# A change to a kernel

A Trainium2 kernel in raw Bass. Each change is traced through the code before it is run; then its result is given, and at the end why.

## The inputs

From the reference program:

~~~python
kernel_name = 'mk_seq_postln_d1_jaxref_r4_91b065'
~~~

The reference program's inputs, by name, type and shape:

~~~text
L0_attn_hidden_states: float32 [8, 1024, 256]
L0_attn_Wq: float32 [256, 256]
L0_attn_bq: float32 [256]
L0_attn_Wk: float32 [256, 256]
L0_attn_bk: float32 [256]
L0_attn_Wv: float32 [256, 256]
L0_attn_bv: float32 [256]
L0_attn_Wo: float32 [256, 256]
L0_attn_bo: float32 [256]
L0_ffn_ln1_g: float32 [256]
L0_ffn_ln1_b: float32 [256]
L0_ffn_w1: float32 [1024, 256]
L0_ffn_b1: float32 [1024]
L0_ffn_ln2_g: float32 [1024]
L0_ffn_ln2_b: float32 [1024]
L0_ffn_w2: float32 [256, 1024]
L0_ffn_b2: float32 [256]
~~~

## The kernel

This version passes the check below.

~~~python
from contextlib import ExitStack
import concourse.bass as bass
from concourse import mybir
F32 = mybir.dt.float32
F32R = mybir.dt.float32r
ALU = mybir.AluOpType
ACT = mybir.ActivationFunctionType
AX = mybir.AxisListType
P = 128
ATTN_EPS = 1e-6
LN_EPS = 1e-5
SCALE_FLOOR = 1e-5
class Uses:
    def __init__(self, first, bank, banks):
        self.first, self.bank, self.banks, self.k = first, bank, banks, 0
    def take(self):
        k = self.k
        self.k += 1
        return self.first + k, (self.bank + k) % self.banks
class Half:
    def __init__(self, n, lap=0):
        self.n, self.lap, self.par = n, lap, n % 2
    def at(self, per_half, k=0):
        return per_half * self.n + k + 2 * per_half * self.lap
    def ahead(self, d):
        return Half(self.n + d, self.lap)
def block_kernel(nc, x, Wq, bq, Wk, bk, Wv, bv, Wo, bo, ln1_g, ln1_b, w1, b1, ln2_g, ln2_b, w2, b2, out):
    B, S, E = x.shape
    HID = w1.shape[0]
    HEADS = 16
    HD = E // HEADS
    TOK = 512
    NH = B * S // TOK
    NT = TOK // P
    EC = E // P
    HC = HID // P
    HB = P // HD
    AW = P + HB
    VW = P + 4
    assert S == 2 * TOK and EC == 2 and HC == 8 and NT == 4 and NH % 2 == 0 and NH >= 6
    T_PRO, M_PRO, F_PRO = 21, 2 * NT, 2 * EC
    T_AT, M_AT, F_AT = [T_PRO], [M_PRO], [F_PRO]
    for n in range(NH + 1):
        near, late = n < NH - 2, n >= 1
        T_AT.append(T_AT[n] + EC * near + NT + NT * late + 2 * EC * (n < NH) + NT)
        M_AT.append(M_AT[n] + NT * near + NT + NT * late)
        F_AT.append(F_AT[n] + EC * near + HC)
    T_PER, M_PER, F_PER = T_AT[3] - T_AT[2], M_AT[3] - M_AT[2], F_AT[3] - F_AT[2]
    assert (2 * T_PER) % 3 == 0 and M_PER % 2 == 0 and F_PER % 2 == 0
    def t_uses(h):
        return Uses(T_AT[h.n] + 2 * T_PER * h.lap, T_AT[h.n] % 3, 3)
    def m_uses(h):
        return Uses(M_AT[h.n] + 2 * M_PER * h.lap, M_AT[h.n] % 2, 2)
    def f_uses(h):
        return Uses(F_AT[h.n] + 2 * F_PER * h.lap, F_AT[h.n] % 2, 2)
    def after(eng, sem, count):
        if not isinstance(count, int) or count > 0:
            eng.wait_ge(sem, count)
    x_v = x.rearrange("b s e -> (b s) e").rearrange("(n p t) e -> p n t e", p=P, t=NT)
    out_v = out.rearrange("b s e -> (b s) e").rearrange("(n p t) e -> p n t e", p=P, t=NT)
    with ExitStack() as ctx:
        def sb(name, shape, dt=F32):
            return ctx.enter_context(nc.sbuf_tensor(name, shape, dt))
        def sem(name):
            return ctx.enter_context(nc.semaphore(name))
        T = [ctx.enter_context(nc.psum_tensor(f"T{i}", [P, 512], F32)) for i in range(3)]
        M = [ctx.enter_context(nc.psum_tensor(f"M{i}", [P, 512], F32)) for i in range(2)]
        F = [ctx.enter_context(nc.psum_tensor(f"F{i}", [P, 512], F32)) for i in range(2)]
        state = ctx.enter_context(nc.psum_tensor("state", [P, 512], F32))
        ident = sb("ident", [P, P])
        ones = sb("ones", [P, P])
        ones_r = sb("ones_r", [1, P], F32R)
        head_mask = sb("head_mask", [P, HB, HD])
        minus_half = sb("minus_half", [P, 2 * NT])
        wq_hi = sb("wq_hi", [P, EC, E], F32R)
        wq_lo = sb("wq_lo", [P, EC, E], F32R)
        wkv_hi = sb("wkv_hi", [P, EC, 2 * E], F32R)
        wkv_lo = sb("wkv_lo", [P, EC, 2 * E], F32R)
        wo_hi = sb("wo_hi", [P, EC, E], F32R)
        wo_lo = sb("wo_lo", [P, EC, E], F32R)
        w1_t = sb("w1_t", [P, EC, HID], F32R)
        w2_t = sb("w2_t", [P, HC, E], F32R)
        VEC = {"bq": (0, EC), "g1": (EC, EC), "c1": (2 * EC, EC), "b1": (3 * EC, HC),
               "g2": (3 * EC + HC, HC), "c2": (3 * EC + 2 * HC, HC)}
        NV = 3 * EC + 3 * HC
        vec_rows = sb("vec_rows", [NV, P])
        vec = sb("vec", [P, NV])
        bq_plus_1 = sb("bq_plus_1", [P, EC])
        minus_bq = sb("minus_bq", [P, EC])
        gc2 = sb("gc2", [P, HC, 2])
        bk_row = sb("bk_row", [1, E])
        bk_hi = sb("bk_hi", [1, E], F32R)
        bk_lo = sb("bk_lo", [1, E], F32R)
        bv_all = sb("bv_all", [P, E])
        bo_all = sb("bo_all", [P, E])
        b2_all = sb("b2_all", [P, E])
        b1_all = sb("b1_all", [P, HC])
        ce_rows = sb("ce_rows", [2, E])
        pick = sb("pick", [2, 2, P])
        c_all = sb("c_all", [P, E])
        e_all = sb("e_all", [P, E])
        abs_part = sb("abs_part", [P, 2, HC])
        abs_sum = sb("abs_sum", [P, 2])
        mean_abs = sb("mean_abs", [P, 2])
        quant = sb("quant", [P, 2])
        step = sb("step", [P, 2])
        x_in = sb("x_in", [P, 2, NT, E])
        xt_hi = sb("xt_hi", [P, EC, TOK], F32R)
        xt_lo = sb("xt_lo", [P, EC, TOK], F32R)
        q_t = sb("q_t", [P, 2, EC, TOK])
        exp_k = sb("exp_k", [P, 2, E])
        k_sb = sb("k_sb", [P, NT, E])
        v_sb = sb("v_sb", [P, NT, EC, VW])
        k_sum = sb("k_sum", [P, EC, 1])
        kv_raw = sb("kv_raw", [P, EC, P])
        kv = sb("kv", [P, EC, AW])
        den = sb("den", [P, NT, HEADS])
        inv_den = sb("inv_den", [P, NT, HEADS])
        attn = sb("attn", [P, NT, E])
        at_hi = sb("at_hi", [P, EC, TOK], F32R)
        at_lo = sb("at_lo", [P, EC, TOK], F32R)
        x_bo = sb("x_bo", [P, 2, NT, E])
        y1 = sb("y1", [P, NT, E])
        z = sb("z", [P, NT, E])
        exp_q = z[:].rearrange("p t e -> p (t e)").rearrange("p (c s) -> p c s", c=EC)
        ht_hi, ht_lo = at_hi, at_lo
        g = sb("g", [P, HC, TOK])
        g_hi = sb("g_hi", [P, 2, HC, TOK], F32R)
        g_lo = sb("g_lo", [P, 2, HC, TOK], F32R)
        x1_e = sb("x1_e", [P, 2, NT, E])
        y2 = sb("y2", [P, 2, NT, E])
        st1 = sb("st1", [P, NT, 6])
        mv1 = sb("mv1", [P, NT, 2])
        var1 = sb("var1", [P, 2, NT])
        r1 = sb("r1", [P, 2, NT])
        st2 = sb("st2", [P, NT, 2, 6])
        mv2 = sb("mv2", [P, NT, 2])
        var2 = sb("var2", [P, NT])
        minus_mean2 = sb("minus_mean2", [P, NT])
        r2 = sb("r2", [P, NT])
        r2_step = sb("r2_step", [P, NT])
        st3 = sb("st3", [P, NT, 6])
        mv3 = sb("mv3", [P, NT, 2])
        var3 = sb("var3", [P, NT])
        r3 = sb("r3", [P, NT])
        mean_r3 = sb("mean_r3", [P, NT])
        shift3 = sb("shift3", [P, NT])
        minus_ones = sb("minus_ones", [P, NT])
        table = sb("table", [P, 2])
        unused = sb("unused", [P, 4])
        w_raw = [y1, z, attn, y2[:, 0]]
        w1_raw, w2_raw = g[:, 0:4, :], g[:, 4:8, :]
        tern_tmp = x1_e
        x_loaded = [sem("x_loaded_0"), sem("x_loaded_1")]
        w_loaded = [sem(f"w_loaded_{i}") for i in range(4)]
        ffn_loaded = [sem("w1_loaded"), sem("w2_loaded")]
        vec_loaded = sem("vec_loaded")
        rows_loaded = sem("rows_loaded")
        setup_made = sem("setup_made")
        prep = sem("prep")
        w_hi_made = sem("w_hi_made")
        t_filled, t_drained = sem("t_filled"), sem("t_drained")
        m_filled, m_drained = sem("m_filled"), sem("m_drained")
        f_filled = sem("f_filled")
        x_hi_made = sem("x_hi_made")
        relu_q_made = sem("relu_q_made")
        relu_k_made = sem("relu_k_made")
        exp_q_made = sem("exp_q_made")
        q_made = sem("q_made")
        exp_k_made = sem("exp_k_made")
        state_summed = sem("state_summed")
        state_step = sem("state_step")
        kv_made = sem("kv_made")
        attn_step = sem("attn_step")
        a_hi_made = sem("a_hi_made")
        x_bo_made = sem("x_bo_made")
        ln1_step = sem("ln1_step")
        r1_made = sem("r1_made")
        x1_made = sem("x1_made")
        x1_e_made = sem("x1_e_made")
        z_made = sem("z_made")
        h_hi_made = sem("h_hi_made")
        gelu_made = sem("gelu_made")
        g_hi_made = sem("g_hi_made")
        g_odd_made = sem("g_odd_made")
        g_lo_made = sem("g_lo_made")
        ln2_step = sem("ln2_step")
        r2_made = sem("r2_made")
        y2_step = sem("y2_step")
        r3_made = sem("r3_made")
        out_made = sem("out_made")
        out_free = [sem("out_free_0"), sem("out_free_1")]
        def vcol(name, k):
            return vec[:, VEC[name][0] + k:VEC[name][0] + k + 1]
        def f32(ap):
            return ap.bitcast(F32)
        block = ctx.enter_context(nc.Block())
        @block.sync
        def _(sp):
            def load_x(h):
                sp.dma_start(x_in[:, h.par], x_v[:, h.at(1)]).then_inc(x_loaded[h.par], 16)
            load_x(Half(0))
            for i, w in enumerate([Wq, Wk, Wv]):
                dst = w_raw[i][:, 0:EC, :]
                sp.dma_start(dst, w.rearrange("(c p) e -> p c e", p=P)).then_inc(w_loaded[i], 16)
            for name, v in (("bq", bq), ("g1", ln1_g), ("c1", ln1_b), ("b1", b1), ("g2", ln2_g), ("c2", ln2_b)):
                at, n = VEC[name]
                sp.dma_start(vec_rows[at:at + n, :], v.rearrange("(c p) -> c p", p=P)).then_inc(vec_loaded, 16)
            sp.dma_start(bk_row[:], bk.rearrange("(a e) -> a e", a=1)).then_inc(rows_loaded, 16)
            for dst, v in ((bv_all, bv), (bo_all, bo), (b2_all, b2)):
                sp.dma_start(dst[:], v.rearrange("(a e) -> a e", a=1).to_broadcast([P, E])).then_inc(rows_loaded, 16)
            sp.dma_start(w1_raw.rearrange("p a (b e) -> p (a b) e", e=E),
                         w1.rearrange("(j p) e -> p j e", p=P)).then_inc(ffn_loaded[0], 16)
            sp.dma_start(w2_raw.rearrange("p (c a) e -> p c (a e)", c=EC),
                         w2.rearrange("(c p) h -> p c h", p=P)).then_inc(ffn_loaded[1], 16)
            sp.dma_start(w_raw[3][:, 0:EC, :], Wo.rearrange("(c p) e -> p c e", p=P)).then_inc(w_loaded[3], 16)
            load_x(Half(1))
            for n in (0, 1):
                sp.wait_ge(t_filled, X_TURNED[n])
                sp.wait_ge(x_bo_made, n + 1)
                load_x(Half(n + 2))
            def half(h):
                if h.n + 4 < NH:
                    sp.wait_ge(t_filled, T_AT[h.n] + EC + 2 * T_PER * h.lap)
                    sp.wait_ge(x_bo_made, h.at(1, 3))
                    load_x(h.ahead(4))
                if h.n >= 1:
                    store(h.ahead(-1))
            def store(h):
                sp.wait_ge(out_made, h.at(NT, NT))
                sp.dma_start(out_v[:, h.at(1)], y2[:, h.par]).then_inc(out_free[h.par], 16)
            half(Half(0))
            half(Half(1))
            with sp.Fori(0, LAPS - 1) as lap:
                half(Half(2, lap))
                half(Half(3, lap))
            for n in range(2 * LAPS, NH):
                half(Half(n))
            store(Half(NH - 1))
            for par in (0, 1):
                sp.wait_ge(out_free[par], 16 * (NH // 2 + 1))
        @block.gpsimd
        def _(pool):
            pool.memset(ident[:], 0.0).then_inc(setup_made, 1)
            pool.memset(head_mask[:], 1.0).then_inc(setup_made, 1)
            pool.wait_ge(setup_made, 2)
            pool.affine_select(out=ident[:], in_=ident[:], compare_op=ALU.not_equal, fill=1.0, base=0,
                               pattern=[[-1, P]], channel_multiplier=1).then_inc(setup_made, 1)
            pool.affine_select(out=head_mask[:], in_=head_mask[:], compare_op=ALU.is_ge, fill=0.0, base=0,
                               pattern=[[-HD, HB], [0, HD]], channel_multiplier=1).then_inc(setup_made, 1)
            pool.wait_ge(setup_made, 4)
            pool.affine_select(out=head_mask[:], in_=head_mask[:], compare_op=ALU.is_ge, fill=0.0, base=HD - 1,
                               pattern=[[HD, HB], [0, HD]], channel_multiplier=-1).then_inc(setup_made, 1)
            pool.memset(ones[:], 1.0).then_inc(setup_made, 1)
            pool.memset(f32(ones_r[:]), 1.0).then_inc(setup_made, 1)
            pool.memset(minus_half[:], -0.5).then_inc(setup_made, 1)
            pool.memset(minus_ones[:], -1.0).then_inc(setup_made, 1)
            pool.memset(v_sb[:], 1.0).then_inc(setup_made, 1)
            pool.wait_ge(setup_made, 10)
            def rows_plus_bo(h):
                pool.wait_ge(x_loaded[h.par], 16 * (h.n // 2 + 1) + 16 * h.lap)
                pool.tensor_tensor(x_bo[:, h.par], x_in[:, h.par], bo_all[:, None, :].to_broadcast([P, NT, E]),
                                   ALU.add).then_inc(x_bo_made, 1)
            pool.wait_ge(rows_loaded, 64)
            rows_plus_bo(Half(0))
            rows_plus_bo(Half(1))
            def power2(h):
                pool.wait_ge(ln2_step, h.at(NT + 2, NT + 2))
                pool.tensor_tensor(r2[:], var2[:], minus_half[:, 0:NT], ALU.pow).then_inc(r2_made, 1)
                pool.wait_ge(r2_made, h.at(2, 1))
                pool.tensor_tensor(r2_step[:], r2[:], step[:, 1:2].to_broadcast([P, NT]), ALU.mult).then_inc(r2_made, 1)
            def power3(h):
                pool.wait_ge(y2_step, h.at(3 * NT + 1, 3 * NT + 1))
                pool.tensor_tensor(r3[:], var3[:], minus_half[:, 0:NT], ALU.pow).then_inc(r3_made, 1)
                pool.wait_ge(r3_made, h.at(3, 1))
                pool.tensor_tensor(mean_r3[:], mv3[:, :, 0], r3[:], ALU.mult).then_inc(r3_made, 1)
                pool.wait_ge(r3_made, h.at(3, 2))
                pool.tensor_tensor(shift3[:], mean_r3[:], minus_ones[:], ALU.mult).then_inc(r3_made, 1)
            def half(h):
                if h.n >= 1:
                    power2(h.ahead(-1))
                pool.wait_ge(ln1_step, h.at(2 * NT + 2, 2 * NT + 2))
                pool.tensor_tensor(r1[:, 1], var1[:, 1], minus_half[:, 0:NT], ALU.pow).then_inc(r1_made, 1)
                pool.tensor_tensor(r1[:, 0], var1[:, 0], minus_half[:, 0:NT], ALU.pow).then_inc(r1_made, 1)
                pool.wait_ge(r1_made, h.at(2, 2))
                if h.n < NH - 2:
                    rows_plus_bo(h.ahead(2))
                for t in range(NT):
                    pool.tensor_scalar(x1_e[:, h.par, t], y1[:, t], mv1[:, t, 0:1], r1[:, 0, t:t + 1],
                                       ALU.subtract, ALU.mult).then_inc(x1_made, 1)
                pool.wait_ge(x1_made, h.at(NT, NT))
                pool.tensor_tensor(x1_e[:, h.par], x1_e[:, h.par], e_all[:, None, :].to_broadcast([P, NT, E]),
                                   ALU.add).then_inc(x1_e_made, 1)
                if h.n >= 1:
                    power3(h.ahead(-1))
            pool.wait_ge(prep, PREP_END)
            half(Half(0))
            half(Half(1))
            with pool.Fori(0, LAPS) as lap:
                half(Half(2, lap))
                half(Half(3, lap))
            for n in TAIL:
                half(Half(n))
            power2(Half(NH - 1))
            power3(Half(NH - 1))
        @block.tensor
        def _(pe):
            def turn(tu, tiles):
                u, bank = tu.take()
                after(pe, t_drained, u - 2)
                for at, src in tiles:
                    mm = pe.transpose(T[bank][:, at * P:at * P + P], src, ident[:])
                mm.then_inc(t_filled, 1)
            def turn_x(h, tu):
                pe.wait_ge(x_loaded[h.par], 16 * (h.n // 2 + 1) + 16 * h.lap)
                for c in range(EC):
                    turn(tu, [(t, x_in[:, h.par, t, c * P:c * P + P]) for t in range(NT)])
            def project_q(h, fu, x_turned):
                pe.wait_ge(t_drained, x_turned)
                for c in range(EC):
                    _, bank = fu.take()
                    if h.n >= 3:
                        pe.wait_ge(gelu_made, h.ahead(-3).at(HC, HC - EC + c + 1))
                    elif h.n >= 1:
                        pe.wait_ge(q_made, (h.n - 1) * EC + c + 1)
                    k = 0
                    for ec in range(EC):
                        for w, xt in ((wq_hi, xt_hi), (wq_hi, xt_lo), (wq_lo, xt_hi)):
                            mm = pe.matmul(F[bank][:], w[:, ec, c * P:c * P + P], xt[:, ec],
                                           start=(k == 0), stop=(k == 3 * EC - 1))
                            k += 1
                    mm.then_inc(f_filled, 1)
            def project_kv(t, mu):
                u, bank = mu.take()
                after(pe, m_drained, u - 1)
                k = 0
                for ec in range(EC):
                    for xt, w in ((xt_hi, wkv_hi), (xt_lo, wkv_hi), (xt_hi, wkv_lo)):
                        pe.matmul(M[bank][:], xt[:, ec, t * P:t * P + P], w[:, ec], start=(k == 0), stop=False)
                        k += 1
                pe.matmul(M[bank][:, 0:E], ones_r[:], bk_hi[:], start=False, stop=False)
                pe.matmul(M[bank][:, 0:E], ones_r[:], bk_lo[:], start=False, stop=True).then_inc(m_filled, 1)
            def sum_state(h, kv_drained):
                if h.par == 0 and h.n >= 2:
                    pe.wait_ge(kv_made, (h.n // 2) * 2 * EC + 2 * EC * h.lap)
                pe.wait_ge(m_drained, kv_drained)
                for t in range(NT):
                    for c in range(EC):
                        first = h.par == 0 and t == 0
                        last = h.par == 1 and t == NT - 1
                        mm = pe.matmul(state[:, c * AW:c * AW + P + 1], k_sb[:, t, c * P:c * P + P],
                                       v_sb[:, t, c, 0:P + 1], start=first and c == 0, stop=last,
                                       skip_group_check=True)
                if h.par == 1:
                    mm.then_inc(state_summed, 1)
            def attend(h, tu):
                pe.wait_ge(kv_made, (h.n // 2 + 1) * 2 * EC + 2 * EC * h.lap)
                pe.wait_ge(q_made, h.at(EC, EC))
                for t in range(NT):
                    u, bank = tu.take()
                    pe.wait_ge(t_drained, u - 2)
                    for c in range(EC):
                        mm = pe.matmul(T[bank][:, c * AW:c * AW + AW], q_t[:, h.par, c, t * P:t * P + P],
                                       kv[:, c], start=True, stop=True)
                    mm.then_inc(t_filled, 1)
            def project_o(t, mu):
                u, bank = mu.take()
                pe.wait_ge(m_drained, u - 1)
                k = 0
                for ec in range(EC):
                    for a, w in ((at_hi, wo_hi), (at_lo, wo_hi), (at_hi, wo_lo)):
                        mm = pe.matmul(M[bank][:, 0:E], a[:, ec, t * P:t * P + P], w[:, ec],
                                       start=(k == 0), stop=(k == 3 * EC - 1))
                        k += 1
                mm.then_inc(m_filled, 1)
            def turn_gelu(h, part, t, tu):
                pe.wait_ge(gelu_made, h.at(HC, part * 4 + 4))
                turn(tu, [(i, g[:, part * 4 + i, t * P:t * P + P]) for i in range(4)])
            def feed_1(h, j, fu):
                _, bank = fu.take()
                if j >= EC:
                    pe.wait_ge(gelu_made, h.at(HC, j - 1))
                elif h.n < NH - 2:
                    pe.wait_ge(q_made, h.ahead(2).at(EC, j + 1))
                else:
                    pe.wait_ge(gelu_made, h.ahead(-1).at(HC, HC - EC + j + 1))
                k = 0
                for ec in range(EC):
                    for part in (ht_hi, ht_lo):
                        mm = pe.matmul(F[bank][:], w1_t[:, ec, j * P:j * P + P], part[:, ec],
                                       start=(k == 0), stop=(k == 2 * EC - 1))
                        k += 1
                mm.then_inc(f_filled, 1)
            def feed_2(h, t, mu):
                u, bank = mu.take()
                pe.wait_ge(g_lo_made, h.at(HC, HC))
                pe.wait_ge(m_drained, u - 1)
                for j in range(HC):
                    for part in (g_hi, g_lo):
                        mm = pe.matmul(M[bank][:, 0:E], part[:, h.par, j, t * P:t * P + P], w2_t[:, j],
                                       start=(j == 0 and part is g_hi), stop=(j == HC - 1 and part is g_lo))
                mm.then_inc(m_filled, 1)
            pe.wait_ge(setup_made, 10)
            tu, mu, fu = Uses(0, 0, 3), Uses(0, 0, 2), Uses(0, 0, 2)
            def turn_square(i):
                pe.wait_ge(w_loaded[i], 16)
                turn(tu, [(ec * EC + oc, w_raw[i][:, oc, ec * P:ec * P + P]) for ec in range(EC) for oc in range(EC)])
            for i in range(3):
                turn_square(i)
            pe.wait_ge(vec_loaded, 6 * 16)
            u, bank = tu.take()
            pe.wait_ge(t_drained, u - 2)
            pe.transpose(T[bank][:, 0:NV], vec_rows[:], ident[0:NV, 0:NV]).then_inc(t_filled, 1)
            turn_x(Half(0), tu)
            pe.wait_ge(prep, PREP_BK)
            project_q(Half(0), fu, tu.first + tu.k)
            for t in range(NT):
                project_kv(t, mu)
            sum_state(Half(0), NT)
            pe.wait_ge(prep, PREP_ABS)
            u, bank = tu.take()
            pe.wait_ge(t_drained, u - 2)
            pe.matmul(T[bank][:, 0:2], ones[:], abs_sum[:], start=True, stop=True).then_inc(t_filled, 1)
            turn_square(3)
            pe.wait_ge(prep, PREP_TERN1)
            w1_q = w1_raw.rearrange("p a (b e) -> p (a b) e", e=E)
            for ec in range(EC):
                for q in range(2):
                    turn(tu, [(i, w1_q[:, 4 * q + i, ec * P:ec * P + P]) for i in range(4)])
            pe.wait_ge(prep, PREP_TERN2)
            w2_q = w2_raw.rearrange("p (c a) e -> p c (a e)", c=EC)
            for q in range(4):
                turn(tu, [(i * EC + dc, w2_q[:, dc, (2 * q + i) * P:(2 * q + i) * P + P])
                          for i in range(2) for dc in range(EC)])
            turn_x(Half(1), tu)
            project_q(Half(1), fu, tu.first + tu.k)
            for t in range(NT):
                project_kv(t, mu)
            sum_state(Half(1), 2 * NT)
            u, bank = tu.take()
            pe.wait_ge(t_drained, u - 2)
            for j in range(HC):
                for ec in range(EC):
                    mm = pe.matmul(T[bank][:, j:j + 1], f32(w1_t[:, ec, j * P:j * P + P]), vcol("c1", ec),
                                   start=(ec == 0), stop=(ec == EC - 1))
            mm.then_inc(t_filled, 1)
            u, bank = tu.take()
            pe.wait_ge(t_drained, u - 2)
            for j in range(HC):
                mm = pe.matmul(T[bank][0:2, 0:E], gc2[:, j], f32(w2_t[:, j]), start=(j == 0), stop=(j == HC - 1))
            mm.then_inc(t_filled, 1)
            pe.wait_ge(t_drained, u + 1)
            u, bank = tu.take()
            for i in range(2):
                mm = pe.matmul(T[bank][:, i * E:i * E + E], pick[:, i], ce_rows[:], start=True, stop=True)
            mm.then_inc(t_filled, 1)
            assert tu.k == T_PRO and mu.k == M_PRO and fu.k == F_PRO
            def half(h):
                tu, mu, fu = t_uses(h), m_uses(h), f_uses(h)
                near, late = h.n < NH - 2, h.n >= 1
                if near:
                    turn_x(h.ahead(2), tu)
                    x_turned = tu.first + tu.k
                attend(h, tu)
                if near:
                    project_q(h.ahead(2), fu, x_turned)
                attn_drained = tu.first + tu.k
                pe.wait_ge(t_drained, attn_drained)
                for c in range(EC):
                    turn(tu, [(t, attn[:, t, c * P:c * P + P]) for t in range(NT)])
                a_turned = tu.first + tu.k
                for t in range(NT):
                    if late:
                        turn_gelu(h.ahead(-1), 1, t, tu)
                    if near and t < 2:
                        project_kv(t, mu)
                pe.wait_ge(t_drained, a_turned)
                for t in range(NT):
                    project_o(t, mu)
                if near:
                    for t in range(2, NT):
                        project_kv(t, mu)
                    sum_state(h.ahead(2), mu.first + mu.k)
                if late:
                    feed_2(h.ahead(-1), 0, mu)
                pe.wait_ge(z_made, h.at(NT, NT))
                for c in range(EC):
                    turn(tu, [(t, z[:, t, c * P:c * P + P]) for t in range(NT)])
                h_turned = tu.first + tu.k
                if late:
                    feed_2(h.ahead(-1), 1, mu)
                    feed_2(h.ahead(-1), 2, mu)
                pe.wait_ge(t_drained, h_turned)
                for j in range(HC):
                    feed_1(h, j, fu)
                    if late and j == 1:
                        feed_2(h.ahead(-1), 3, mu)
                    if j >= 4:
                        turn_gelu(h, 0, j - 4, tu)
            half(Half(0))
            half(Half(1))
            with pe.Fori(0, LAPS) as lap:
                half(Half(2, lap))
                half(Half(3, lap))
            for n in TAIL:
                half(Half(n))
            tu, mu = t_uses(Half(NH)), m_uses(Half(NH))
            for t in range(NT):
                turn_gelu(Half(NH - 1), 1, t, tu)
            for t in range(NT):
                feed_2(Half(NH - 1), t, mu)
        @block.scalar
        def _(act):
            def hi_parts(sem_made, dst, tu, scale=None):
                for c in range(EC):
                    u, bank = tu.take()
                    act.wait_ge(t_filled, u + 1)
                    act.activation(dst[:, c], T[bank][:], ACT.Identity,
                                   scale=1.0 if scale is None else vcol(scale, c)).then_inc(sem_made, 1)
            def exps_q(h, fu):
                for c in range(EC):
                    u, bank = fu.take()
                    act.wait_ge(f_filled, u + 1)
                    after(act, q_made, h.ahead(-1).at(EC, c + 1))
                    act.activation(exp_q[:, c], F[bank][:], ACT.Relu, scale=-1.0,
                                   bias=minus_bq[:, c:c + 1]).then_inc(relu_q_made, 1)
                    act.wait_ge(relu_q_made, h.at(EC, c + 1))
                    act.activation(exp_q[:, c], exp_q[:, c], ACT.Exp, scale=-1.0).then_inc(exp_q_made, 1)
            def keys_values(h, t, mu):
                u, bank = mu.take()
                act.wait_ge(m_filled, u + 1)
                act.activation(v_sb[:, t, :, 0:P], M[bank][:, E:2 * E].rearrange("p (c m) -> p c m", c=EC),
                               ACT.Identity)
                after(act, m_drained, u - 1)
                act.activation(exp_k[:, t % 2], M[bank][:, 0:E], ACT.Relu, scale=-1.0,
                               bias=ones[:, 0:1]).then_inc(relu_k_made, 1)
                act.wait_ge(relu_k_made, h.at(NT, t + 1))
                act.activation(exp_k[:, t % 2], exp_k[:, t % 2], ACT.Exp, scale=-1.0).then_inc(exp_k_made, 1)
            def make_out(h):
                act.wait_ge(r3_made, h.at(3, 3))
                for t in range(NT):
                    act.activation(y2[:, h.par, t], y2[:, h.par, t], ACT.Identity, scale=r3[:, t:t + 1],
                                   bias=shift3[:, t:t + 1]).then_inc(out_made, 1)
            tu, mu, fu = Uses(0, 0, 3), Uses(0, 0, 2), Uses(0, 0, 2)
            def weight_hi(dst):
                u, bank = tu.take()
                act.wait_ge(t_filled, u + 1)
                act.activation(dst, T[bank][:].rearrange("p (c e) -> p c e", c=EC),
                               ACT.Identity).then_inc(w_hi_made, 1)
            act.wait_ge(setup_made, 10)
            weight_hi(wq_hi[:])
            weight_hi(wkv_hi[:, :, 0:E])
            weight_hi(wkv_hi[:, :, E:2 * E])
            tu.take()
            hi_parts(x_hi_made, xt_hi, tu)
            act.wait_ge(prep, PREP_VEC)
            exps_q(Half(0), fu)
            for t in range(NT):
                keys_values(Half(0), t, mu)
            tu.take()
            weight_hi(wo_hi[:])
            for _ in range(8):
                tu.take()
            hi_parts(x_hi_made, xt_hi, tu)
            exps_q(Half(1), fu)
            for t in range(NT):
                keys_values(Half(1), t, mu)
            act.wait_ge(prep, PREP_END)
            def half(h):
                tu, mu, fu = t_uses(h), m_uses(h), f_uses(h)
                near, late = h.n < NH - 2, h.n >= 1
                if near:
                    hi_parts(x_hi_made, xt_hi, tu)
                for t in range(NT):
                    tu.take()
                if near:
                    exps_q(h.ahead(2), fu)
                hi_parts(a_hi_made, at_hi, tu)
                if late:
                    for t in range(NT):
                        tu.take()
                if near:
                    keys_values(h.ahead(2), 0, mu)
                    keys_values(h.ahead(2), 1, mu)
                for t in range(NT):
                    mu.take()
                if near:
                    keys_values(h.ahead(2), 2, mu)
                    keys_values(h.ahead(2), 3, mu)
                act.activation(table[:, 0:1], ones[:, 0:1], ACT.Gelu)
                hi_parts(h_hi_made, ht_hi, tu, scale="g1")
                for j in range(HC):
                    u, bank = fu.take()
                    act.wait_ge(f_filled, u + 1)
                    if late and j % 4 == 0:
                        act.wait_ge(g_lo_made, h.ahead(-1).at(HC, j + 4))
                    if late and j == HC // 2:
                        make_out(h.ahead(-1))
                    act.activation(g[:, j], F[bank][:], ACT.Gelu, scale=step[:, 0:1],
                                   bias=b1_all[:, j:j + 1]).then_inc(gelu_made, 1)
                    if j % 2 == 0:
                        act.wait_ge(gelu_made, h.at(HC, j + 1))
                        act.activation(g_hi[:, h.par, j], g[:, j], ACT.Identity,
                                       scale=vcol("g2", j)).then_inc(g_hi_made, 1)
                if near and h.n < NH - 3:
                    act.activation(table[:, 1:2], ones[:, 0:1], ACT.Exp)
            half(Half(0))
            half(Half(1))
            with act.Fori(0, LAPS) as lap:
                half(Half(2, lap))
                half(Half(3, lap))
            for n in TAIL:
                half(Half(n))
            make_out(Half(NH - 1))
        @block.vector
        def _(dve):
            def lo_parts(sem_made, made, hi, lo, tu, scale=None):
                for c in range(EC):
                    u, bank = tu.take()
                    dve.wait_ge(sem_made, made + c + 1)
                    if scale is None:
                        ins = dve.tensor_tensor(lo[:, c], T[bank][:], f32(hi[:, c]), ALU.subtract)
                    else:
                        ins = dve.scalar_tensor_tensor(lo[:, c], T[bank][:], vcol(scale, c), f32(hi[:, c]),
                                                       ALU.mult, ALU.subtract)
                    ins.then_inc(t_drained, 1)
            def make_q(h, fu):
                for c in range(EC):
                    _, bank = fu.take()
                    dve.wait_ge(exp_q_made, h.at(EC, c + 1))
                    dve.scalar_tensor_tensor(q_t[:, h.par, c], F[bank][:], bq_plus_1[:, c:c + 1], exp_q[:, c],
                                             ALU.add, ALU.max).then_inc(q_made, 1)
            def make_k(h, t, mu):
                _, bank = mu.take()
                dve.wait_ge(exp_k_made, h.at(NT, t + 1))
                dve.tensor_tensor(k_sb[:, t], exp_k[:, t % 2], M[bank][:, 0:E], ALU.max).then_inc(m_drained, 1)
            def carry_wait():
                dve.memset(unused[:, 3:4], 0.0)
            def make_kv(h):
                done = (h.n // 2) + h.lap
                dve.wait_ge(state_summed, done + 1)
                sums = state[:, 0:EC * AW].rearrange("p (c w) -> p c w", c=EC)
                dve.tensor_copy(k_sum[:], sums[:, :, P:P + 1]).then_inc(state_step, 1)
                dve.wait_ge(state_step, 3 * done + 1)
                for c in range(EC):
                    dve.scalar_tensor_tensor(kv_raw[:, c], bv_all[:, c * P:c * P + P], k_sum[:, c],
                                             state[:, c * AW:c * AW + P], ALU.mult, ALU.add).then_inc(state_step, 1)
                dve.wait_ge(state_step, 3 * done + 3)
                for c in range(EC):
                    dve.tensor_tensor(kv[:, c, 0:P], kv_raw[:, c], head_mask[:].rearrange("p h m -> p (h m)"),
                                      ALU.mult).then_inc(kv_made, 1)
                    dve.tensor_scalar(kv[:, c, P:AW], head_mask[:, :, 0], k_sum[:, c], None,
                                      ALU.mult).then_inc(kv_made, 1)
            def attn_sums(bank):
                return T[bank][:, 0:EC * AW].rearrange("p (c w) -> p c w", c=EC)
            def make_attn(h, tu):
                for pair in range(0, NT, 2):
                    tiles = [(t, *tu.take()) for t in (pair, pair + 1)]
                    for t, u, bank in tiles:
                        dve.wait_ge(t_filled, u + 1)
                        dve.tensor_scalar(den[:, t].rearrange("p (c h) -> p c h", c=EC), attn_sums(bank)[:, :, P:AW],
                                          ATTN_EPS, None, ALU.add).then_inc(attn_step, 1)
                    for i, (t, u, bank) in enumerate(tiles):
                        dve.wait_ge(attn_step, h.at(2 * NT, 2 * pair + 1 + i))
                        dve.reciprocal(inv_den[:, t], den[:, t]).then_inc(attn_step, 1)
                    for i, (t, u, bank) in enumerate(tiles):
                        dve.wait_ge(attn_step, h.at(2 * NT, 2 * pair + 3 + i))
                        dve.tensor_tensor(attn[:, t].rearrange("p (c h m) -> p c h m", c=EC, h=HB),
                                          attn_sums(bank)[:, :, 0:P].rearrange("p c (h m) -> p c h m", h=HB),
                                          inv_den[:, t].rearrange("p (c h) -> p c h", c=EC)[:, :, :, None]
                                          .to_broadcast([P, EC, HB, HD]), ALU.mult).then_inc(t_drained, 1)
            def gelu_stats(part, t, tu):
                u, bank = tu.take()
                dve.wait_ge(t_filled, u + 1)
                dve.bn_stats(st2[:, t, part], T[bank][:]).then_inc(t_drained, 1)
            def gelu_moments(h, stats_drained):
                dve.wait_ge(t_drained, stats_drained)
                after(dve, r2_made, h.at(2, 0))
                carry_wait()
                for t in range(NT):
                    dve.bn_aggr(mv2[:, t], st2[:, t].rearrange("p a s -> p (a s)")).then_inc(ln2_step, 1)
                dve.wait_ge(ln2_step, h.at(NT + 2, NT))
                dve.tensor_scalar(var2[:], mv2[:, :, 1], LN_EPS, None, ALU.add).then_inc(ln2_step, 1)
                dve.tensor_scalar(minus_mean2[:], mv2[:, :, 0], -1.0, None, ALU.mult).then_inc(ln2_step, 1)
            def make_y1(h, mu):
                dve.wait_ge(x_bo_made, h.at(1, 1))
                after(dve, x1_made, h.at(NT, 0))
                for t in range(NT + 1):
                    if t < NT:
                        u, bank = mu.take()
                        dve.wait_ge(m_filled, u + 1)
                        dve.tensor_tensor(y1[:, t], M[bank][:, 0:E], x_bo[:, h.par, t], ALU.add).then_inc(m_drained, 1)
                    if t >= 1:
                        dve.wait_ge(m_drained, u if t < NT else u + 1)
                        dve.bn_stats(st1[:, t - 1], y1[:, t - 1]).then_inc(ln1_step, 1)
                dve.wait_ge(ln1_step, h.at(2 * NT + 2, NT))
                carry_wait()
                for t in range(NT):
                    dve.bn_aggr(mv1[:, t], st1[:, t]).then_inc(ln1_step, 1)
                dve.wait_ge(ln1_step, h.at(2 * NT + 2, 2 * NT))
                dve.tensor_scalar(var1[:, 0], mv1[:, :, 1], LN_EPS, None, ALU.add).then_inc(ln1_step, 1)
                dve.tensor_scalar(var1[:, 1], mv1[:, :, 1], 1.0 + LN_EPS, LN_EPS * LN_EPS, ALU.mult,
                                  ALU.add).then_inc(ln1_step, 1)
            def make_z(h):
                dve.wait_ge(r1_made, h.at(2, 1))
                for t in range(NT):
                    dve.tensor_scalar(z[:, t], y1[:, t], mv1[:, t, 0:1], r1[:, 1, t:t + 1], ALU.subtract,
                                      ALU.mult).then_inc(z_made, 1)
            def drain_f(h, t, mu):
                u, bank = mu.take()
                if t == 0:
                    dve.wait_ge(ln2_step, h.at(NT + 2, NT + 2))
                    dve.wait_ge(out_free[h.par], 16 * (h.n // 2 + 1) + 16 * h.lap)
                dve.wait_ge(m_filled, u + 1)
                dve.scalar_tensor_tensor(y2[:, h.par, t], c_all[:], minus_mean2[:, t:t + 1], M[bank][:, 0:E],
                                         ALU.mult, ALU.add).then_inc(m_drained, 1)
                return u
            def make_y2(h, t, drained):
                if t == 0:
                    dve.wait_ge(r2_made, h.at(2, 2))
                    dve.wait_ge(x1_e_made, h.at(1, 1))
                dve.wait_ge(m_drained, drained + 1)
                dve.scalar_tensor_tensor(y2[:, h.par, t], y2[:, h.par, t], r2_step[:, t:t + 1], x1_e[:, h.par, t],
                                         ALU.mult, ALU.add).then_inc(y2_step, 1)
            def y2_moments(h):
                Y = 3 * NT + 1
                for t in range(NT):
                    dve.wait_ge(y2_step, h.at(Y, t + 1))
                    dve.bn_stats(st3[:, t], y2[:, h.par, t]).then_inc(y2_step, 1)
                after(dve, r3_made, h.at(3, 0))
                dve.wait_ge(y2_step, h.at(Y, 2 * NT))
                carry_wait()
                for t in range(NT):
                    dve.bn_aggr(mv3[:, t], st3[:, t]).then_inc(y2_step, 1)
                dve.wait_ge(y2_step, h.at(Y, 3 * NT))
                dve.tensor_scalar(var3[:], mv3[:, :, 1], LN_EPS, None, ALU.add).then_inc(y2_step, 1)
            def make_g_lo(h, j):
                if j % 2 == 0:
                    dve.wait_ge(g_hi_made, h.at(HC // 2, j // 2 + 1))
                else:
                    dve.wait_ge(gelu_made, h.at(HC, j + 1))
                    dve.tensor_scalar(g_hi[:, h.par, j], g[:, j], vcol("g2", j), None,
                                      ALU.mult).then_inc(g_odd_made, 1)
                    dve.wait_ge(g_odd_made, h.at(HC // 2, j // 2 + 1))
                dve.scalar_tensor_tensor(g_lo[:, h.par, j], g[:, j], vcol("g2", j), f32(g_hi[:, h.par, j]), ALU.mult,
                                         ALU.subtract).then_inc(g_lo_made, 1)
            steps = [0]
            def done(ins):
                steps[0] += 1
                ins.then_inc(prep, 1)
            def settled():
                dve.wait_ge(prep, steps[0])
            tu, mu, fu = Uses(0, 0, 3), Uses(0, 0, 2), Uses(0, 0, 2)
            def weight_lo(n, hi, lo):
                u, bank = tu.take()
                dve.wait_ge(w_hi_made, n)
                dve.tensor_tensor(lo, T[bank][:].rearrange("p (c e) -> p c e", c=EC), f32(hi),
                                  ALU.subtract).then_inc(t_drained, 1)
            dve.wait_ge(setup_made, 10)
            weight_lo(1, wq_hi[:], wq_lo[:])
            weight_lo(2, wkv_hi[:, :, 0:E], wkv_lo[:, :, 0:E])
            weight_lo(3, wkv_hi[:, :, E:2 * E], wkv_lo[:, :, E:2 * E])
            u, bank = tu.take()
            dve.wait_ge(t_filled, u + 1)
            dve.tensor_copy(vec[:], T[bank][:, 0:NV]).then_inc(t_drained, 1)
            dve.wait_ge(t_drained, u + 1)
            done(dve.tensor_scalar(bq_plus_1[:], vec[:, 0:EC], 1.0, None, ALU.add))
            done(dve.tensor_scalar(minus_bq[:], vec[:, 0:EC], -1.0, None, ALU.mult))
            done(dve.tensor_copy(gc2[:, :, 0], vec[:, VEC["g2"][0]:VEC["g2"][0] + HC]))
            done(dve.tensor_copy(gc2[:, :, 1], vec[:, VEC["c2"][0]:VEC["c2"][0] + HC]))
            dve.wait_ge(rows_loaded, 64)
            done(dve.tensor_scalar(bk_row[:], bk_row[:], 1.0, None, ALU.add))
            assert steps[0] == PREP_VEC
            settled()
            done(dve.tensor_copy(bk_hi[:], bk_row[:]))
            settled()
            done(dve.tensor_tensor(bk_lo[:], bk_row[:], f32(bk_hi[:]), ALU.subtract))
            assert steps[0] == PREP_BK
            lo_parts(x_hi_made, 0, xt_hi, xt_lo, tu)
            make_q(Half(0), fu)
            for t in range(NT):
                make_k(Half(0), t, mu)
            for i, w in enumerate((w1_raw, w2_raw)):
                dve.wait_ge(ffn_loaded[i], 16)
                done(dve.tensor_reduce(abs_part[:, i], w.rearrange("p a (b e) -> p (a b) e", e=E), AX.X, ALU.add,
                                       apply_absolute_value=True))
            settled()
            done(dve.tensor_reduce(abs_sum[:], abs_part[:], AX.X, ALU.add))
            assert steps[0] == PREP_ABS
            u, bank = tu.take()
            dve.wait_ge(t_filled, u + 1)
            dve.tensor_scalar(mean_abs[:], T[bank][:, 0:2], 1.0 / (E * HID), SCALE_FLOOR, ALU.mult,
                              ALU.max).then_inc(t_drained, 1)
            weight_lo(4, wo_hi[:], wo_lo[:])
            dve.wait_ge(t_drained, u + 1)
            done(dve.reciprocal(quant[:], mean_abs[:]))
            settled()
            done(dve.reciprocal(step[:], quant[:]))
            for i, w in enumerate((w1_raw, w2_raw)):
                tmp = tern_tmp[:].rearrange("p a t e -> p (a t e)").rearrange("p (a b) -> p a b", a=4)
                done(dve.tensor_scalar(tmp, w, quant[:, i:i + 1], -0.5, ALU.mult, ALU.is_lt))
                settled()
                done(dve.tensor_scalar(w, w, quant[:, i:i + 1], 0.5, ALU.mult, ALU.is_gt))
                settled()
                done(dve.tensor_tensor(w, w, tmp, ALU.subtract))
                settled()
                assert steps[0] == (PREP_TERN1, PREP_TERN2)[i]
            for ec in range(EC):
                for q in range(2):
                    u, bank = tu.take()
                    dve.wait_ge(t_filled, u + 1)
                    dve.tensor_copy(w1_t[:, ec, q * 512:q * 512 + 512], T[bank][:]).then_inc(t_drained, 1)
            for q in range(4):
                u, bank = tu.take()
                dve.wait_ge(t_filled, u + 1)
                dve.tensor_copy(w2_t[:, 2 * q:2 * q + 2], T[bank][:].rearrange("p (i e) -> p i e", i=2)
                                ).then_inc(t_drained, 1)
            lo_parts(x_hi_made, EC, xt_hi, xt_lo, tu)
            make_q(Half(1), fu)
            for t in range(NT):
                make_k(Half(1), t, mu)
            make_kv(Half(1))
            u, bank = tu.take()
            dve.wait_ge(t_filled, u + 1)
            dve.scalar_tensor_tensor(b1_all[:], T[bank][:, 0:HC], step[:, 0:1], vec[:, VEC["b1"][0]:VEC["b1"][0] + HC],
                                     ALU.mult, ALU.add).then_inc(t_drained, 1)
            for i in range(2):
                done(dve.tensor_scalar(pick[:, i], ones[0:2, :], ident[0:2, i:i + 1], None, ALU.mult))
            settled()
            u, bank = tu.take()
            dve.wait_ge(t_filled, u + 1)
            dve.tensor_copy(ce_rows[:], T[bank][0:2, 0:E]).then_inc(t_drained, 1)
            u, bank = tu.take()
            dve.wait_ge(t_filled, u + 1)
            done(dve.tensor_copy(c_all[:], T[bank][:, 0:E]))
            dve.scalar_tensor_tensor(e_all[:], T[bank][:, E:2 * E], step[:, 1:2], b2_all[:], ALU.mult,
                                     ALU.add).then_inc(t_drained, 1)
            dve.wait_ge(t_drained, u + 1)
            for par in (0, 1):
                dve.memset(unused[:, par:par + 1], 0.0).then_inc(out_free[par], 16)
            done(dve.memset(unused[:, 2:3], 0.0))
            assert steps[0] == PREP_END and tu.k == T_PRO
            def half(h):
                tu, mu, fu = t_uses(h), m_uses(h), f_uses(h)
                near, late = h.n < NH - 2, h.n >= 1
                if near:
                    lo_parts(x_hi_made, h.ahead(2).at(EC), xt_hi, xt_lo, tu)
                make_attn(h, tu)
                if near:
                    make_q(h.ahead(2), fu)
                lo_parts(a_hi_made, h.at(EC), at_hi, at_lo, tu)
                for t in range(NT):
                    if late:
                        gelu_stats(1, t, tu)
                    if near and t < 2:
                        make_k(h.ahead(2), t, mu)
                if late:
                    gelu_moments(h.ahead(-1), tu.first + tu.k)
                make_y1(h, mu)
                if near:
                    make_k(h.ahead(2), 2, mu)
                    make_k(h.ahead(2), 3, mu)
                make_z(h)
                if near and h.par == 1:
                    make_kv(h.ahead(2))
                drained = []
                if late:
                    drained.append(drain_f(h.ahead(-1), 0, mu))
                lo_parts(h_hi_made, h.at(EC), ht_hi, ht_lo, tu, scale="g1")
                if late:
                    for t in (1, 2):
                        drained.append(drain_f(h.ahead(-1), t, mu))
                        make_y2(h.ahead(-1), t - 1, drained[t - 1])
                for j in range(HC):
                    make_g_lo(h, j)
                    if late and j == 1:
                        drained.append(drain_f(h.ahead(-1), 3, mu))
                        make_y2(h.ahead(-1), 2, drained[2])
                        make_y2(h.ahead(-1), 3, drained[3])
                        y2_moments(h.ahead(-1))
                    if j >= 4:
                        gelu_stats(0, j - 4, tu)
            half(Half(0))
            half(Half(1))
            with dve.Fori(0, LAPS) as lap:
                half(Half(2, lap))
                half(Half(3, lap))
            for n in TAIL:
                half(Half(n))
            last = Half(NH - 1)
            tu, mu = t_uses(Half(NH)), m_uses(Half(NH))
            for t in range(NT):
                gelu_stats(1, t, tu)
            gelu_moments(last, tu.first + tu.k)
            drained = [drain_f(last, 0, mu)]
            for t in range(1, NT):
                drained.append(drain_f(last, t, mu))
                make_y2(last, t - 1, drained[t - 1])
            make_y2(last, NT - 1, drained[NT - 1])
            y2_moments(last)
PREP_VEC = 5
PREP_BK = 7
PREP_ABS = 10
PREP_TERN1 = 15
PREP_TERN2 = 18
PREP_END = 22
X_TURNED = (6, 18)
LAPS = 6
TAIL = (14, 15)
_INS = ['L0_attn_hidden_states', 'L0_attn_Wq', 'L0_attn_bq', 'L0_attn_Wk', 'L0_attn_bk', 'L0_attn_Wv', 'L0_attn_bv',
        'L0_attn_Wo', 'L0_attn_bo', 'L0_ffn_ln1_g', 'L0_ffn_ln1_b', 'L0_ffn_w1', 'L0_ffn_b1', 'L0_ffn_ln2_g',
        'L0_ffn_ln2_b', 'L0_ffn_w2', 'L0_ffn_b2']
def kernel(**inputs):
    import numpy as _np
    import concourse.bacc as _bacc
    from concourse import mybir as _mybir
    from concourse.bass_utils import run_bass_kernel_spmd as _run
    nc = _bacc.Bacc("TRN2", target_bir_lowering=False, num_devices=1)
    arrays, args = {}, []
    for name in _INS:
        a = _np.ascontiguousarray(inputs[name])
        arrays[f"in_{name}"] = a
        args.append(nc.dram_tensor(f"in_{name}", a.shape, _mybir.dt.from_np(a.dtype), kind="ExternalInput").ap())
    shape = inputs['L0_attn_hidden_states'].shape
    args.append(nc.dram_tensor("out_0", shape, _mybir.dt.float32, kind="ExternalOutput").ap())
    block_kernel(nc, *args)
    r = _run(nc, [arrays], core_ids=[0])
    return r.results[0]["out_0"]
~~~

## The check

Each version is built for the chip and then run in the instruction-level simulator with its race detector on. The run must end, and the outputs must be finite and agree with the reference within bounds. A version can fail by a data race, a semaphore race, a deadlock, NaN or inf, wrong values, a read of memory that it has not written, or a refusal by the build. The simulator fills memory that was never written with NaN and refuses most reads of bytes that still belong to an earlier tile.

## Change 1, to the kernel above

~~~diff
--- before.py
+++ after.py
@@ -143,6 +143,8 @@
         mv3 = sb("mv3", [P, NT, 2])
         var3 = sb("var3", [P, NT])
         r3 = sb("r3", [P, NT])
+        mean_r1 = sb("mean_r1", [P, NT])
+        shift1 = sb("shift1", [P, NT])
         mean_r3 = sb("mean_r3", [P, NT])
         shift3 = sb("shift3", [P, NT])
         minus_ones = sb("minus_ones", [P, NT])
@@ -271,6 +273,7 @@
                 pool.tensor_tensor(r2_step[:], r2[:], step[:, 1:2].to_broadcast([P, NT]), ALU.mult).then_inc(r2_made, 1)
             def power3(h):
                 pool.wait_ge(y2_step, h.at(3 * NT + 1, 3 * NT + 1))
+                after(pool, out_made, h.at(NT))
                 pool.tensor_tensor(r3[:], var3[:], minus_half[:, 0:NT], ALU.pow).then_inc(r3_made, 1)
                 pool.wait_ge(r3_made, h.at(3, 1))
                 pool.tensor_tensor(mean_r3[:], mv3[:, :, 0], r3[:], ALU.mult).then_inc(r3_made, 1)
@@ -282,12 +285,16 @@
                 pool.wait_ge(ln1_step, h.at(2 * NT + 2, 2 * NT + 2))
                 pool.tensor_tensor(r1[:, 1], var1[:, 1], minus_half[:, 0:NT], ALU.pow).then_inc(r1_made, 1)
                 pool.tensor_tensor(r1[:, 0], var1[:, 0], minus_half[:, 0:NT], ALU.pow).then_inc(r1_made, 1)
-                pool.wait_ge(r1_made, h.at(2, 2))
+                pool.wait_ge(r1_made, h.at(4, 2))
+                pool.tensor_tensor(mean_r1[:], mv1[:, :, 0], r1[:, 0], ALU.mult).then_inc(r1_made, 1)
+                pool.wait_ge(r1_made, h.at(4, 3))
+                pool.tensor_tensor(shift1[:], mean_r1[:], minus_ones[:], ALU.mult).then_inc(r1_made, 1)
+                pool.wait_ge(r1_made, h.at(4, 4))
                 if h.n < NH - 2:
                     rows_plus_bo(h.ahead(2))
                 for t in range(NT):
-                    pool.tensor_scalar(x1_e[:, h.par, t], y1[:, t], mv1[:, t, 0:1], r1[:, 0, t:t + 1],
-                                       ALU.subtract, ALU.mult).then_inc(x1_made, 1)
+                    pool.tensor_scalar(x1_e[:, h.par, t], y1[:, t], r1[:, 0, t:t + 1], shift1[:, t:t + 1],
+                                       ALU.mult, ALU.add).then_inc(x1_made, 1)
                 pool.wait_ge(x1_made, h.at(NT, NT))
                 pool.tensor_tensor(x1_e[:, h.par], x1_e[:, h.par], e_all[:, None, :].to_broadcast([P, NT, E]),
                                    ALU.add).then_inc(x1_e_made, 1)
@@ -594,14 +601,14 @@
                     act.wait_ge(f_filled, u + 1)
                     if late and j % 4 == 0:
                         act.wait_ge(g_lo_made, h.ahead(-1).at(HC, j + 4))
-                    if late and j == HC // 2:
-                        make_out(h.ahead(-1))
                     act.activation(g[:, j], F[bank][:], ACT.Gelu, scale=step[:, 0:1],
                                    bias=b1_all[:, j:j + 1]).then_inc(gelu_made, 1)
                     if j % 2 == 0:
                         act.wait_ge(gelu_made, h.at(HC, j + 1))
                         act.activation(g_hi[:, h.par, j], g[:, j], ACT.Identity,
                                        scale=vcol("g2", j)).then_inc(g_hi_made, 1)
+                if late:
+                    make_out(h.ahead(-1))
                 if near and h.n < NH - 3:
                     act.activation(table[:, 1:2], ones[:, 0:1], ACT.Exp)
             half(Half(0))
@@ -702,7 +709,7 @@
                 dve.tensor_scalar(var1[:, 1], mv1[:, :, 1], 1.0 + LN_EPS, LN_EPS * LN_EPS, ALU.mult,
                                   ALU.add).then_inc(ln1_step, 1)
             def make_z(h):
-                dve.wait_ge(r1_made, h.at(2, 1))
+                dve.wait_ge(r1_made, h.at(4, 1))
                 for t in range(NT):
                     dve.tensor_scalar(z[:, t], y1[:, t], mv1[:, t, 0:1], r1[:, 1, t:t + 1], ALU.subtract,
                                       ALU.mult).then_inc(z_made, 1)
@@ -877,6 +884,7 @@
                         drained.append(drain_f(h.ahead(-1), 3, mu))
                         make_y2(h.ahead(-1), 2, drained[2])
                         make_y2(h.ahead(-1), 3, drained[3])
+                    if late and j == 3:
                         y2_moments(h.ahead(-1))
                     if j >= 4:
                         gelu_stats(0, j - 4, tu)
~~~

### Trace

1. The diff, hunk by hunk.
 - New SBUF tiles `mean_r1` and `shift1`, each [P, 4] fp32.
 - `power3` gains `after(pool, out_made, h.at(NT))` before writing `r3`.
 - Pool `half`: two new ops make `mean_r1` and `shift1`; `r1_made` goes from 2 to 4 per half; the `x1_e` op becomes y1*r1 + shift1.
 - Act `half`: `make_out(h.ahead(-1))` moves from before gelu j = 4 to after the j loop.
 - `make_z` waits `h.at(4, 1)`.
 - Dve `half`: `y2_moments` moves from j == 1 to j == 3.

2. Space. Setup constants, weights and vectors come to 45928 bytes per partition. The large working tiles from `x_in` to `y2` add 164552, mostly `g` 16384, `g_hi` and `g_lo` 32768 each. The small statistics tiles from `st1` to `unused` add 712. Total before: 211192. The Trainium skill's SBUF page gives 224 KiB less 16 KiB of descriptor scratch, 212992. The new tiles add 32 bytes, giving 211224. Even if every small tile were rounded up to 32 bytes, the sum stays near 211.6 thousand, over 1 KiB under.

3. `r1_made` counts. Pool increments in half n are: r1[:, 1], r1[:, 0], mean_r1, shift1, so 4n+1 to 4n+4.
 - Half 0: pool waits 2, 3, 4; dve `make_z` waits 1.
 - `Half(2, lap)` at lap 0: 10, 11, 12 and 9. At lap 5: `4*2 + 2 + 8*5` = 50, which is 4*12+2.
 - Half 15: 62, 63, 64; dve 61.
 No other wait on `r1_made` exists, so no old factor of 2 is left behind. The wait of 4n+1 falls to the r1[:, 1] op, issued first, the same op as before.

4. New operands. `mean_r1` reads `mv1[:, :, 0]` and `r1[:, 0]`. `mv1` is complete at `ln1_step >= h.at(10, 10)`, waited first. `r1[:, 0]` is complete at count 4n+2. `shift1` waits for `mean_r1` at 4n+3, and the `x1_e` ops wait for 4n+4. The GPSIMD page warns that consecutive Pool instructions are no barrier between cores; here every dependent pair has a semaphore wait, so that warning is met. All are SBUF fp32, and the strided `mv1` operand has the shape of `mv3[:, :, 0]`. `shift1` = -mean*r1, so y1*r1 + shift1 equals (y1 - mean)*r1 up to rounding: the sign is right.

5. Can the next half overwrite what these ops read? `mv1` and `y1` are rewritten in `make_y1`, after `after(dve, x1_made, h.at(NT, 0))`. The four `x1_e` increments of the previous half come after pool's wait of 4n+4, so the `mean_r1` read has ended. The next half's `shift1` write is on pool, behind `pool.wait_ge(x1_made, h.at(NT, NT))` of the earlier half. `mean_r1` is consumed before 4n+4. Each reuse has a wait between.

6. Moving `y2_moments` to j == 3. It needs `y2_step` counts from four `make_y2` calls at or before j == 1, all earlier on dve. `make_g_lo` for j = 2 and 3 now lie between and touch only `g`, `g_hi`, `g_lo` and, as a read, `vec`. The `mv3`, `var3` overwrite is still behind `after(dve, r3_made, h.at(3, 0))`. Counts do not change: Y = 13 per half in the same order. The reuse of `r2_step` and `x1_e` by pool still follows dve's own `y2_step` waits of that half.

7. Moving `make_out`. Does pool now overwrite `r3` or `shift3` while act still reads them? `power3(m)` waits `out_made >= 4m`. For m = 0 the count is integer 0 and no wait is emitted. For m = 1 in the loop the count is `4 + 8*lap`: 4 at lap 0, meaning all of `make_out(0)`; 44 at lap 5, meaning halves 0 to 10, right for m = 11. In the tail, m = 15 waits 60. `out_made` is raised only by act, four per half in order. The overwrite is closed by that wait, which precedes the `r3` write.

8. Does the new wait close a cycle? Act at the end of half h waits for `power3(h-1)`. Pool reaches it at the end of its half h and needs two things.
 - `y2_step` of h-1 from dve at j == 3. Dve there needs gelu up to j = 3 and `g_hi` 0 and 2, which act issues before its block, and `feed_2(h-1, 3)`, which PE issues at j == 1.
 - `out_made` of h-2, which act raised at the end of half h-1, from `power3(h-2)` at the end of pool's half h-1.
 First trip: half 1 makes `power3(0)` with no out wait, then act runs `make_out(0)`. Half 2: `power3(1)` wants 4, already raised. Last: pool `power3(14)` in half 15 wants 56, from act's half 14; `make_out(14)` raises 60; the tail `power3(15)` wants 60; the tail `make_out(15)` follows. The dependencies run strictly backward.

9. SP and `out_free`. `store(n)` runs in SP half n+1 and waits for act's end of half n+1. `drain_f(n+2)`, in dve half n+3, needs that store. Act finishes half n+1 without half n+3, so it is reachable. SP's `load_x(h+4)` precedes its blocking `store(h-1)`, and the delayed following load is for data needed two halves later. No circle forms.

10. What ordering went with the removed block at j == 4? It held act until `r3_made` of h-1. Gelu writes to `g[:, 4:8]` must follow PE's `turn_gelu(h-1, 1)`: act waits `f_filled`, raised by `feed_1(h, j)` later on PE, and matmuls complete in program order. Dve's reads of `g` are covered by `act.wait_ge(g_lo_made, ...)` at j = 0 and 4. `g_hi[h.par]` was last read by `feed_2(h-2)`, all in PE half h-1, before `feed_1(h)`. These orders do not rest on the moved wait.

11. `y2` in the late `make_out(h-1)`: dve's `drain_f(h)` in half h+1 writes the other parity, and the same parity waits `out_free`. `bn_stats` reads ended before `r3_made` rose. Identity needs no particular table set, since the cheap fillers sit in every set, so running after gelu and before the `Exp` warm-up gives right values.

12. Weighing. No count, shape or missing order turned up. The riskiest new access is pool's `r3`/`shift3` rewrite against the later `make_out`; `after(pool, out_made, h.at(NT))` closes it with right counts in the first, looped and tail halves. The forecast is that the version passes.

Verdict before the run: it passes the check (chance of passing: 92 in 100).

### Result

The version passed the check.

## Why change 1 passed

A near version failed with a data race:

~~~text
RaceCondition: Single-core race (core 0)
WRITE(r3) without proper synchronization with prior op READ(r3) which is Activation instruction #635, but this WRITE is only synchronized with Activation instructions through #634.
Prior Instruction I-3099 : ACT Activation wait:S[r3_made]>=45 out=[dt.float32@y2_set:[[2048, 128], [1, 256]]] in=[dt.float32@y2_set:[[2048, 128], [1, 256]], dt.float32@shift3_set:[[4, 128], [1, 1]], dt.float32@r3_set:[[4, 128], [1, 1]], 0] func=ActivationFunctionType.Identity  update:S[out_made]++1
[cut]
~~~

From that version to this one:

~~~diff
--- before.py
+++ after.py
@@ -274,4 +274,5 @@
             def power3(h):
                 pool.wait_ge(y2_step, h.at(3 * NT + 1, 3 * NT + 1))
+                after(pool, out_made, h.at(NT))
                 pool.tensor_tensor(r3[:], var3[:], minus_half[:, 0:NT], ALU.pow).then_inc(r3_made, 1)
                 pool.wait_ge(r3_made, h.at(3, 1))
~~~

The riskiest place is the rewrite of `r3` and `shift3` by `power3` while the moved `make_out` still reads them. `after(pool, out_made, h.at(NT))` closes it: for half m it waits for 4m, so all earlier `make_out` calls are complete.

The near version differs only by that line. Its message names `WRITE(r3)` against an Activation read that waits `S[r3_made]>=45`. Since 45 = 3*14 + 3, that read belongs to `make_out` of half 14, so the write is `power3(Half(NH - 1))`. Activation #635 is likely the first of the four, right after the last gelu of half 15.

Elsewhere the order already follows indirectly: `y2_moments` of half m needs gelus of half m+1, which Activation issues after `make_out` of half m-1. In the tail no gelu follows `make_out` of half 14, so only the new wait, 4*15 = 60, orders them. Before the change, `if late and j == HC // 2:` put `make_out` ahead of gelus 4 to 7, which the tail's `turn_gelu` waits for.

The deciding rule comes from the code and the message: a rewrite by another engine needs a semaphore chain from the completion of the last read. No chip run is shown.

The trace in hindsight. The forecast was right. Step 7 decided it, with the correct counts 4, 44 and 60. Recounting gives 211192 bytes before and 211224 after, `r1_made` waits of 50 at lap 5 and 62 in half 15, and `out_made` waits of 56 and 60.

Step 10 listed what the removed block ordered but left out the one order that mattered: gelus 4 to 7 of half 15 used to stand between `make_out` of half 14 and the tail's `power3`. Step 7 reached the closing line without saying that the wait binds only there. The pass settles the space estimate of step 2 and the cycle question of step 8. No step rested on left-out lines.

To carry over. When a reader of a single-buffered tile moves later on its queue, check which later instruction's semaphore used to prove that the read had ended, above all in the tail after a loop, where no following iteration supplies one. A direct wait on the reader's own completion, with the count worked out for that last use, closes it.
